# A change to a kernel

A Trainium2 kernel in raw Bass. Each change is traced through the code before it is run; then its result is given, and at the end why.

## The inputs

The reference program's inputs, by name, type and shape:

~~~text
L0_attn_x: float32 [8, 512, 128]
L0_attn_w_qkv: float32 [128, 384]
L0_attn_w_out: float32 [128, 128]
L0_ffn_router_w: float32 [7, 128]
L0_ffn_w_gate: float32 [7, 128, 512]
L0_ffn_w_up: float32 [7, 128, 512]
L0_ffn_w_down: float32 [7, 512, 128]
L0_ffn_sw_gate: float32 [1, 128, 512]
L0_ffn_sw_up: float32 [1, 128, 512]
L0_ffn_sw_down: float32 [1, 512, 128]
L1_attn_W_qkv: float32 [384, 128]
L1_attn_W_out: float32 [128, 128]
L1_ffn_gate_W: float32 [128, 8]
L1_ffn_gate_b: float32 [8]
L1_ffn_W1: float32 [8, 128, 256]
L1_ffn_b1: float32 [8, 256]
L1_ffn_W2: float32 [8, 256, 128]
L1_ffn_b2: float32 [8, 128]
L1_ffn_ln_gamma: float32 [128]
L1_ffn_ln_beta: float32 [128]
~~~

## The kernel

This version passes the check below. Parts that the changes do not touch are left out, as marked.

~~~python
import struct
from contextlib import ExitStack
import concourse.bass as bass
from concourse import mybir
F32 = mybir.dt.float32
BF16 = mybir.dt.bfloat16
U32 = mybir.dt.uint32
I32 = mybir.dt.int32
ALU = mybir.AluOpType
ACT = mybir.ActivationFunctionType
AX = mybir.AxisListType
P = 128
D = 128
S = 512
B = 8
NT = S // P
# ... lines 17 to 30 left out
EPS = 1e-5
# ... lines 32 to 138 left out
def attention(nc, X, const, w, scratch, causal, due=None, gate=None, routed=None):
# ... lines 140 to 142 left out
    U = 8 if causal else 10
    R = 2 if causal else NT + 1
# ... lines 145 to 154 left out
    with nc.cleanup_on_exit(), ExitStack() as ctx:
# ... lines 156 to 160 left out
        KS = sb("ks", [P, H, S], BF16)
        E = routed.E if causal else sb("e", [P, NE, 2 * S])
# ... lines 163 to 200 left out
        BOTH = sb("both", [P, 2, S])
# ... lines 202 to 204 left out
        ST = ctx.enter_context(nc.psum_tensor(L + "st", [P, 2, 2 * S], F32))
        SM = ctx.enter_context(nc.psum_tensor(L + "sm", [P, 2, S], F32))
        OA = ctx.enter_context(nc.psum_tensor(L + "oa", [P, S], F32))
        MI = ctx.enter_context(nc.psum_tensor(L + "mi", [P, S], F32))
        s_ones = sem("ones")
        s_pad = None if causal else sem("pad")
# ... lines 211 to 220 left out
        s_xt = sem("xt")
# ... lines 222 to 232 left out
        s_st = sem("st")
        s_ex = sem("ex")
        s_tri = sem("tri")
        s_pv = sem("pv")
        s_ev = sem("ev")
# ... lines 238 to 252 left out
        if causal:
            WG, WU, WD, XB, WS, YS, SOURCE, s_in = (routed.WG, routed.WU, routed.WD, routed.XB, routed.WS, routed.YS, routed.SOURCE,
# ... lines 255 to 257 left out
            UP = ST[:, :, :].rearrange("p i (w f) -> p i w f", w=2)
            TX, Y = OA[:, 0:P], MI[:, 0:D]
            s_out = [sem(f"out{q}") for q in range(RING0)]
            s_tx, s_rx, s_up, s_sg, s_h, s_y, s_ys = (sem(n) for n in ("stx", "srx", "sup", "ssg", "sh", "sy", "sys"))
# ... lines 262 to 272 left out
        if gate:
# ... lines 274 to 293 left out
            s_r = sem("gr")
# ... lines 295 to 300 left out
            s_sc = [sem(f"gsc{i}") for i in range(RING1)]
            s_pad = sem("gpad")
# ... lines 303 to 310 left out
        if gate:
            experts = Experts(nc, const, gate, sb, sem, s_r, s_gw, marks, ST, SM, OA, MI, QS, KS, E)
        SLOTS = B * NG
# ... lines 314 to 346 left out
        def slot(n):
# ... lines 348 to 405 left out
            for i in range(U):
# ... lines 407 to 411 left out
                if n and i < CUT and n + 1 < SLOTS:
                    top = [("smax", n + 1, AHEAD + sum(LATE[:i]) + j) for j in range(LATE[i])]
                if n and i >= CUT and n + 2 < SLOTS:
                    top = [("smax", n + 2, sum(EARLY[:i - CUT]) + j) for j in range(EARLY[i - CUT])]
                lead = 1 if causal else 0
                ev += top[:lead] + [("scores", n, i)] + top[lead:] + at.get(i, [])
# ... lines 418 to 424 stand in the diff
        order.append(("ready", 0))
        for n in range(SLOTS):
            order += slot(n)
        rest = [("pv", SLOTS - 1, r) for r in range(R)]
        rest += [("evac", SLOTS - 1), ("sel", SLOTS - 1), ("heads_T", B - 1), ("out_proj", B - 1)]
        if gate:
            b, q = B - 1, len(GROUPS) - 1
# ... lines 432 to 440 stand in the diff
            if b and (name == "values" or not causal):
                return MI[:, :]
            if causal and not b:
                return SM[:, int(name == "rot"), :]
            if name == "xT":
                return MI[:, :]
            if b >= 2:
                return ST[:, int(name == "rot"), S:2 * S]
# ... lines 449 to 464 left out
        def walk(eng, handlers):
            turn = -1
            for e in order:
                turn += e[0] in BANK
                if e[0] == "ready" and eng is nc.tensor:
                    if causal:
                        eng.wait_ge(s_rope, 8)
                    else:
                        eng.wait_ge(s_mark, NT)
                    eng.wait_ge(s_init, 2 * NV)
                    eng.wait_ge(s_ones, NONES)
                if e[0] not in handlers:
                    continue
                own = e[0] in ("proj", "rot", "values") and e[1] == 0
                if e[0] in BANK and eng is nc.tensor and turn and not own:
                    eng.wait_ge(*emptied(turn - 1))
                of = (e[1],) if e[0] in SEQ else (e[1], e[1] % NG, e[1] // NG)
                handlers[e[0]](*of, turn, *e[2:])
# ... lines 483 to 492 left out
        block = ctx.enter_context(nc.Block())
        @block.vector
        def _(dve):
# ... lines 496 to 550 left out
            def smax(n, g, b, turn, j):
                hs, t = j // NT, j % NT
                dve.wait_ge(s_sm, SMU * n + j + 1)
                if causal:
                    if j == 0 and n >= 2:
                        dve.wait_ge(s_ms, 4 * (n - 1))
                    t, first, heads = TILES[j]
# ... lines 558 to 599 left out
            def sel(n, g, b, turn):
# ... lines 601 to 634 left out
            def out_proj(b, turn):
# ... lines 636 to 642 left out
            def ones(b, turn, which, g=0):
# ... lines 644 to 646 left out
            def routed_block(i, turn):
# ... lines 648 to 666 left out
            def g_norm(b, turn):
# ... lines 668 to 685 left out
            def g_logits(b, turn):
# ... lines 687 to 692 left out
            def g_soft(q, turn, part):
                lo, hi = GROUPS[q]
                T = NT * (hi - lo)
# ... lines 696 to 702 left out
                def first(j):
# ... lines 704 to 725 left out
            def g_place(q, turn):
                lo, hi = GROUPS[q]
                T = NT * (hi - lo)
                dve.wait_ge(s_full, turns.index(("g_count", q)) + 1)
                base = gate.BASE[:, (q - 1) % 2]
                AT, EQ = gate.AT[:, :, 0:T, :], gate.EQ[:, :, 0:T, :]
                if q:
                    for b in range(*GROUPS[q - 1]):
                        dve.wait_ge(s_sc[b % RING1], 16 * NT * (b // RING1 + 1))
# ... lines 735 to 742 left out
            def g_early(q, turn, part):
# ... lines 744 to 746 left out
                if next(sooner[0], None):
                    marks["table", SOONER] = st.n
            def finish(b, turn):
                last = (len(GROUPS) - 1) % 2
                dve.wait_ge(s_gc, len(GROUPS))
                marks["padded"] = st(dve.tensor_copy, route.PAD[:, :, :], gate.BASE[:, last, :, :])
                for j in range(2):
                    st(dve.tensor_tensor, gate.COUNT[:, j, :], gate.BASE[:, last, j, :], const["base"], ALU.subtract)
                for _ in route.table(st, dve, 0, gate.COUNT[:, 0, :], USED1 - EARLY1):
# ... lines 756 to 766 stand in the diff
        @block.tensor
        def _(pe):
            def xT(b, turn):
                if not due and b == 0:
                    pe.wait_ge(s_c, 16)
# ... lines 772 to 776 left out
            def lend(b, side, second):
# ... lines 778 to 780 left out
                if b >= 2:
# ... lines 782 to 784 left out
                    pe.wait_ge(s_ex, U * n + 3 + second)
                    lent[second] = now + 1
            stage = [0, 0]
            def proj(b, turn, side):
                if not due and b == 0 and side == 0:
                    pe.wait_ge(s_w, 32)
                pe.wait_ge(s_xt, b + 1)
# ... lines 792 to 795 left out
            def rot(b, turn, side):
                pe.wait_ge(s_xt, b + 1)
# ... lines 798 to 800 left out
            def turn_rows(i):
                pe.wait_ge(s_in[i % QUEUE0], 16 * (i // QUEUE0) + 16)
                if i:
                    pe.wait_ge(s_rx, i)
                pe.transpose(TX, XB[:, i % QUEUE0, 0:D], const["ident"]).then_inc(s_tx, 1)
            loaded_words = {}
            def routed_block(i, turn):
# ... lines 808 to 842 left out
            def smax(n, g, b, turn, j):
# ... lines 844 to 854 left out
                if causal:
                    t, first, heads = TILES[j]
# ... lines 857 to 944 left out
            def sel(n, g, b, turn):
# ... lines 946 to 949 left out
            def heads_T(b, turn):
# ... lines 951 to 954 left out
            def out_proj(b, turn):
# ... lines 956 to 959 left out
            def g_turn(b, turn):
# ... lines 961 to 964 left out
            def g_logits(b, turn):
# ... lines 966 to 972 left out
            def g_count(q, turn):
                pe.wait_ge(s_r, marks["chosen", q])
                T = NT * (GROUPS[q][1] - GROUPS[q][0])
                route.count(pe, counted(T), s_full, 0, T)
            passes = experts.tensor(pe) if gate else ()
            def eblock(i, turn):
# ... lines 979 to 987 stand in the diff
            if gate:
                for _ in passes:
                    pass
        @block.scalar
        def _(act):
            def xT(b, turn):
                if b:
                    act.wait_ge(s_vs, NV * b)
                lay(turn, bank(b, "xT", 0), xnT[:, :], s_xt)
            def norm_rows(b, turn):
                if causal and b >= 2:
                    act.wait_ge(s_shift, b - 1)
                    act.wait_ge(s_xt, b)
# ... lines 1001 to 1028 left out
            def routed_block(i, turn):
# ... lines 1030 to 1063 left out
            def evac(n, g, b, turn):
# ... lines 1065 to 1086 left out
            def heads_T(b, turn):
# ... lines 1088 to 1090 left out
            def g_rows(b, turn):
                act.wait_ge(s_gsh, b + 1)
                room(act, b)
                for t in range(NT):
                    m = act.activation(ROWS[:, b % RING1 * NT + t, 0:D], X[:, b * NT + t, :], ACT.Identity,
                                       bias=gsh[:, b % 2, t:t + 1], scale=grs[:, b % 2, t:t + 1])
                m.then_inc(s_grow, 1)
                act.activation(ROWS[:, rows_of(b), IN_TOKEN].bitcast(U32), const["steps"][:, b * NT:(b + 1) * NT], ACT.Identity,
                               bias=const["row"]).then_inc(s_gtok, 1)
            def g_turn(b, turn):
                act.wait_ge(s_res, b + 1)
                lay(turn, MI[:, :], OT[:, :], s_gxt)
            def g_soft(q, turn, part):
                if part == 0:
# ... lines 1105 to 1115 stand in the diff
                    act.activation(ROWS[:, rows_of(b), IN_W0:IN_W0 + 2],
                                   route.BEST[:, :, k * NT:(k + 1) * NT].rearrange("p j t -> p t j"), ACT.Copy
                                   ).then_inc(s_gwt, 1)
            passes = experts.scalar(act) if gate else ()
# ... lines 1120 to 1130 stand in the diff
        @block.gpsimd
        def _(pool):
            def results(b, turn, t, j):
                if j and t == 0:
                    pool.wait_ge(s_yg[b % 4], 16 * 2 * NT * (b // 4) + (0 if b % 4 < 2 else 16 * NT))
                at = bass.IndirectOffsetOnAxis(ap=due[0][:, j, b * NT + t:b * NT + t + 1], axis=0)
                pool.indirect_dma_start(X[:, b * NT + t, :], None, due[1], at, compute_op=ALU.add
                                        ).then_inc(s_yg[b % 4], 16)
            def routed_block(i, turn):
# ... lines 1140 to 1218 left out
            def ones(b, turn, which, g=0):
# ... lines 1220 to 1250 left out
            def sel(n, g, b, turn):
# ... lines 1252 to 1269 left out
            def loads(part, turn):
                if part == 0:
# ... lines 1272 to 1276 left out
                    pool.memset(gate.B2[:, :, :], 0.0).then_inc(s_gb2, 1)
            def g_norm(b, turn):
# ... lines 1279 to 1281 left out
                pool.tensor_scalar(grs[:, b % 2, :], gmv[:, b % 2, :, 1], EPS, None, ALU.add).then_inc(s_gpow, 1)
# ... lines 1283 to 1285 left out
            def g_beta(b, turn):
# ... lines 1287 to 1293 left out
            def g_put(q, turn):
                pool.wait_ge(s_r, marks["placed", q])
# ... lines 1296 to 1298 left out
            def scatter(b, turn, t):
# ... lines 1300 to 1302 left out
                    pool.wait_ge(s_gtok, b + 1)
                    pool.wait_ge(s_gwt, b + 1)
                    pool.wait_ge(s_gnx, b + 1)
                k = (b - GROUPS[group_of(b)][0]) * NT + t
                at = bass.IndirectOffsetOnAxis(ap=route.IDX[:, 0, k:k + 1], axis=0)
# ... lines 1308 to 1317 stand in the diff
        @block.sync
        def _(sp):
            if not due:
                const["first"](sp, s_x, s_c, s_w)
                const["others"](sp)
            def parts_out(b, turn, side):
# ... lines 1324 to 1336 left out
            def stacks(b, turn, g):
                if b:
                    sp.wait_ge(s_st, U * (NG * (b - 1) + g + 1))
# ... lines 1340 to 1354 left out
            def routed_block(i, turn):
# ... lines 1356 to 1359 left out
            def ones(b, turn, which, g=0):
# ... lines 1361 to 1366 left out
            def rows(n, g, b, turn):
                sp.wait_ge(s_mr, n + 1)
                if n >= NG:
                    sp.wait_ge(s_st, U * (n - NG + 1))
# ... lines 1371 to 1373 left out
            def loads(part, turn):
# ... lines 1375 to 1378 left out
                if part == 1:
                    sp.dma_start(gate.W1[:, :, 0:F1], gate.w1.rearrange("e d h -> d e h")).then_inc(s_gw, 16)
                    sp.dma_start(gate.W1[:, :, F1:FW], gate.b1.rearrange("h (e c) -> h e c", c=HB1)).then_inc(s_gw, 16)
                    sp.wait_ge(s_gb2, 1)
                    sp.dma_start(gate.B2[0:1, :, :], gate.b2.rearrange("(a e) d -> a e d", a=1)).then_inc(s_gw, 16)
                    sp.dma_start(gate.GA[:, :], gate.gamma.partition_broadcast(P)).then_inc(s_gw, 16)
                    sp.wait_ge(s_gz, 3)
                    sp.dma_start(gate.rounds[0][SPARE * P:(SPARE + 1) * P], gate.ZE[:, 0:IN_ROW]).then_inc(s_gw, 16)
                    sp.dma_start(gate.rounds[1][SPARE * P:(SPARE + 1) * P], gate.ZE[:, :]).then_inc(s_gw, 16)
                if part == 2:
                    for side in range(2):
                        sp.wait_ge(s_pt[side], NPT * B)
# ... lines 1391 to 1411 stand in the diff
def constants():
    import numpy as np
    p = np.arange(P)
    big = np.float32(1e30)
    freqs = (1.0 / np.float32(10000.0) ** (np.arange(0, DH, 2, dtype=np.float32) / DH)).astype(np.float32)
    angle = np.outer(freqs[(p % DH) // 2], np.arange(S, dtype=np.float32)).astype(np.float32)
    marks = np.zeros((P, NT), np.float32)
    for i in range(SPLIT):
        marks[MR0 + i:MR0 + NT * SPLIT:SPLIT] = np.eye(NT)
    parts = {
# ... lines 1422 to 1436 left out
        "block": np.tile(np.arange(72, dtype=np.float32), (P, 1)),
# ... lines 1438 to 1443 left out
    at, n = {}, 0
    for name, a in parts.items():
        at[name] = (n, n + a.shape[1])
        n += a.shape[1]
    return np.concatenate([a.astype(np.float32) for a in parts.values()], axis=1), at
def setup(nc, ctx, c_dram, at, x_dram, X, w0qkv, w0out, w1qkv, w1out, w1rot, s_late):
    def sb(name, shape, dt=F32):
        return ctx.enter_context(nc.sbuf_tensor(name, shape, dt))
    const = {}
    C = sb("const", [P, c_dram.shape[1]])
# ... lines 1454 to 1457 left out
    W1 = sb("w1t", [P, 3 * D])
# ... lines 1459 to 1465 left out
    def others(sp):
# ... lines 1467 to 1470 left out
        sp.dma_start(W1[:, :], w1qkv).then_inc(s_late, 16)
# ... lines 1472 to 1474 left out
    def first(sp, s_x, s_c, s_w):
# ... lines 1476 to 1486 left out
NE1 = 8
F1 = 256
HB1 = F1 // P
ROUNDS = 2
BOOST = 0.5
TOP = 8
# ... lines 1493 to 1498 left out
DONE1 = 2 * NT * NE0
BLOCKS1 = 40
USED1 = 39
LATER = 11
# ... lines 1503 to 1511 stand in the diff
ROWS_PLAN = (("g_norm", 10), ("g_shift", 12), ("g_rows", 13), ("g_turn", 14), ("g_logits", 15), ("g_beta", 19))
PAIR_PLAN = ((("g_soft", 21, 0), ("g_soft", 22, 1), ("g_soft", 24, 2), ("g_soft", 27, 3), ("g_soft", 28, 4), ("g_soft", 30, 5), ("g_count", 33), ("g_place", 34), ("g_put", 37)), (39, 43, 47, 48, 48, 50, 53, 55))
SINGLE_PLAN = ((("g_soft", 20, 0), ("g_soft", 21, 1), ("g_soft", 22, 2), ("g_soft", 23, 3), ("g_soft", 25, 4), ("g_soft", 25, 5), ("g_count", 27), ("g_place", 26), ("g_put", 28)), (29, 30, 31, 31))
LOADS_PLAN = (36, 68, 228)
SOONER_GROUP = 2
# ... lines 1517 to 1519 left out
RING = 8
FARBITS = 13
FAR = 1 << FARBITS
FW = F1 + HB1
LOADED = 8
IN_XB = D
IN_TOKEN, IN_W0, IN_W1, IN_NEXT = range(2 * D, 2 * D + 4)
IN_ROW = 2 * D + 4
Z0 = IN_ROW
MID_ROW = Z0 + D
TT = B * NT
CAP = B * S + P
# ... lines 1532 to 1552 left out
class Routing:
    def __init__(self, nc, ctx, name, const, experts, together, blocks, tiles):
        def sb(n, shape, dt=F32):
            return ctx.enter_context(nc.sbuf_tensor(name + n, shape, dt))
        self.const, self.E, self.together, self.N, self.T = const, experts, together, blocks, tiles
# ... lines 1558 to 1563 left out
        self.HB = sb("HB", [P, self.sets, tiles, TOP], BF16)
# ... lines 1565 to 1567 left out
        self.PAD = sb("PAD", [P, self.sets, TOP], U32)
# ... lines 1569 to 1607 left out
    def count(self, pe, PO, sem, lo, hi):
        for i in range(self.sets):
            T = PO.shape[2] - 1
# ... lines 1611 to 1626 left out
    def table(self, st, dve, i, total, N):
        E, const = self.E, self.const
        if i == SOONER:
            st(dve.tensor_tensor, self.CNT[:, :], total, const["base"], ALU.subtract)
        else:
            st(dve.tensor_copy, self.CNT[:, :], total)
        st(dve.tensor_tensor, self.GT[:, :, :], self.CNT[:, :].rearrange("p (e a) -> p e a", a=1).broadcast_to(
            [P, TOP, TT]), across(const["steps"], [P, TOP, TT]), ALU.is_ge if i == SOONER else ALU.is_gt)
        if i == SOONER:
            yield
        st(dve.tensor_reduce, self.NB[:, :], self.GT[:, :, :], AX.X, ALU.add)
        if i == SOONER:
            st(dve.tensor_scalar, self.NB[:, :], self.NB[:, :], -1.0, None, ALU.add)
        elif i == 0:
            st(dve.tensor_tensor, self.NB[:, :], self.NB[:, :], self.TAKEN[:, :], ALU.subtract)
        st(dve.tensor_tensor, self.SQ[:, :, :], across(self.NB[:, :], [P, TOP, TOP]),
           const["upto"].rearrange("p (a e) -> p a e", a=TOP), ALU.mult)
        st(dve.tensor_reduce, self.END[:, :], self.SQ[:, :, :], AX.X, ALU.add)
        st(dve.tensor_tensor, self.BEG[:, :], self.END[:, :], self.NB[:, :], ALU.subtract)
        yield
        st(dve.tensor_tensor, self.K[:, :], const["base_block"], self.BEG[:, :], ALU.subtract)
        if i == SOONER:
            st(dve.tensor_scalar, self.TAKEN[:, :], self.BEG[:, :], -1.0, float(N), ALU.mult, ALU.add)
            st(dve.scalar_tensor_tensor, self.TAKEN[:, :], self.TAKEN[:, :], 0.0, self.NB[:, :], ALU.max, ALU.min)
            yield
        elif i == 0:
            st(dve.tensor_tensor, self.K[:, :], self.K[:, :], self.TAKEN[:, :], ALU.add)
        shape = [P, N, E]
        block = const["block"][:, 0:N].rearrange("p (j a) -> p j a", a=1).broadcast_to(shape)
        GE, ON, RJ = (x[:, 0:N, 0:E] for x in (self.GE, self.ON, self.RJ))
        st(dve.tensor_tensor, GE, block, across(self.END[:, 0:E], shape), ALU.is_ge)
        yield
        st(dve.tensor_tensor, ON, block, across(self.BEG[:, 0:E], shape), ALU.is_ge)
        st(dve.tensor_tensor, ON, ON, GE, ALU.subtract)
        yield
        st(dve.tensor_tensor, RJ, block, across(self.K[:, 0:E], shape), ALU.add)
        st(dve.tensor_tensor, RJ, RJ, ON, ALU.mult)
        yield
        EJ, RB = self.ER[:, 0, 0:N], self.ER[:, 1, 0:N]
        st(dve.tensor_reduce, EJ, GE, AX.X, ALU.add)
        st(dve.tensor_scalar, EJ, EJ, float(TOP - 1), None, ALU.min)
        yield
        st(dve.tensor_reduce, RB, RJ, AX.X, ALU.add)
        st(dve.scalar_tensor_tensor, RB, GE[:, :, E - 1], float(SPARE), RB, ALU.mult, ALU.add)
        n = st(dve.tensor_copy, self.TAB[:, i, :, 0:N], self.ER[:, :, 0:N])
        yield n
class Routed:
    def __init__(self, nc, ctx, const, rows, results):
        def sb(name, shape, dt=F32):
            return ctx.enter_context(nc.sbuf_tensor("a" + name, shape, dt))
        self.rows, self.results = rows, results
# ... lines 1678 to 1685 left out
        at = QUEUE0 * OUT_ROW
        self.XB = self.ROWS[:, 0:at].rearrange("p (q n) -> p q n", n=OUT_ROW)
        self.WS = self.ROWS[:, at:at + 4 * F0].rearrange("p (i w f) -> p i w f", i=2, w=2)
        self.YS = const["w0"][:, :].rearrange("p (q d) -> p q d", d=D)
        self.s_in = [nc.alloc_semaphore(name=f"ain{q}") for q in range(QUEUE0)]
def route_and_share(nc, X, const, routed, SLOT, rows_dram, router, gate, up, down, sgate, sup, sdown):
    WG = routed.WG.rearrange("p (e f) -> p e f", e=NX0)
    WU = routed.WU.rearrange("p (e f) -> p e f", e=NX0)
    WD = routed.WD.rearrange("p (e c d) -> p e c d", e=NX0, c=HB0)
    SOURCE, XB, s_in = routed.SOURCE, routed.XB, routed.s_in
    with nc.cleanup_on_exit(), ExitStack() as ctx:
        def sb(name, shape, dt=F32):
            return ctx.enter_context(nc.sbuf_tensor("a" + name, shape, dt))
        def sem(name):
            return nc.alloc_semaphore(name="a" + name)
        def ps(name, shape):
            return ctx.enter_context(nc.psum_tensor("a" + name, shape, F32))
        route = Routing(nc, ctx, "a", const, NE0, True, BLOCKS0, TT)
        RT = sb("rt", [P, NE0])
        ROWS = sb("rows", [P, 2, TT, OUT_ROW])
        XT = sb("xT", [P, B * S])
# ... lines 1707 to 1713 left out
        BLOCK = sb("block", [P, 2, TT])
        TOKEN = sb("token", [P, 2, TT])
        HL = sb("hl", [P, RING, P])
        HB = sb("hb", [P, RING, BLOCKS0])
# ... lines 1718 to 1722 left out
        HT = sb("ht", [P, 3, S])
        G = ps("g", [P, 2, S])
        U = ps("u", [P, 2, S])
        Y = ps("y", [P, NT * D])
# ... lines 1727 to 1730 left out
        PO = ps("po", [P, S])
        WORDS = PO[:, S - BLOCKS0:S]
        PO = PO[:, 0:(TT + 1) * TOP].rearrange("p (a t e) -> p a t e", a=1, e=TOP)
# ... lines 1734 to 1736 left out
        s_first = sem("first")
# ... lines 1738 to 1744 left out
        s_xt = sem("xt")
        s_rb = sem("rb")
        s_r = sem("r")
# ... lines 1748 to 1753 left out
        s_rows = sem("rows")
        s_gu = sem("gu")
        s_sg = sem("sg")
        s_h = sem("h")
        s_y = sem("y")
# ... lines 1759 to 1761 left out
        marks = {}
# ... lines 1763 to 1836 left out
        def walk(handlers):
            for event in events():
                if event[0] in handlers:
                    handlers[event[0]](*event[1:])
        block = ctx.enter_context(nc.Block())
# ... lines 1842 to 1920 left out
                st(dve.tensor_tensor, route.ON[:, :, :], const["block"][:, 0:BLOCKS0].rearrange("p (j a) -> p j a", a=1)
                   .broadcast_to(shape), across(route.END[:, :], shape), ALU.is_equal)
# ... lines 1923 to 1939 left out
                    dve.tensor_scalar(HB[:, m % RING, :], const["block"][:, 0:BLOCKS0], BLOCK[:, j, t:t + 1], TOKEN[:, j, t:t + 1],
                                      ALU.is_equal, ALU.mult).then_inc(s_hb, 1)
            def hidden(n):
                dve.wait_ge(s_sg, n + 1)
                if n > 2:
                    dve.wait_ge(s_y, n - 2)
                dve.tensor_tensor(HT[:, n % 3, :], SG[:, n % 2, :], U[:, n % 2, :], ALU.mult).then_inc(s_h, 1)
# ... lines 1947 to 1977 left out
        def _(pe):
# ... lines 1979 to 1997 left out
            def count(h):
# ... lines 1999 to 2035 left out
        def _(act):
            def rows(b, j):
                act.wait_ge(s_sh, b + 1)
                for t in range(NT):
                    m = act.activation(ROWS[:, j, b * NT + t, 0:D], X[:, b * NT + t, :], ACT.Identity,
                                       bias=shift[:, b, t:t + 1], scale=rstd[:, b, t:t + 1])
# ... lines 2042 to 2080 left out
class Gate:
    def __init__(self, nc, ctx, const, routed, rounds, goals, gate_w, gate_b, w1, b1, w2, b2, gamma, beta):
        def sb(name, shape, dt=F32):
            return ctx.enter_context(nc.sbuf_tensor("b" + name, shape, dt))
        self.rounds, self.goals, self.gate_w, self.gate_b, self.w1, self.b1, self.w2, self.b2, self.gamma, self.beta = (
            rounds, goals, gate_w, gate_b, w1, b1, w2, b2, gamma, beta)
        self.LATE = routed.LATE
        self.W1 = routed.LATE[:, 0:NE1 * FW].rearrange("p (e f) -> p e f", e=NE1)
        self.W2 = sb("w2", [P, NE1, HB1, D])
        self.B2 = routed.LATE[:, NE1 * FW:NE1 * (FW + D)].rearrange("p (e d) -> p e d", e=NE1)
# ... lines 2091 to 2095 left out
        self.ZE = sb("ze", [P, MID_ROW])
        self.BASE = sb("base", [P, 2, 2, TOP])
        self.COUNT = sb("count", [P, 2, TOP])
        self.AT = sb("at", [P, 2, 2 * NT, TOP])
        self.EQ = sb("eq", [P, 2, 2 * NT, TOP])
        self.route = Routing(nc, ctx, "b", const, NE1, False, BLOCKS1, 2 * NT)
    def sums(self):
        return self.LATE[:, NE1 * (FW + D):NE1 * (FW + 2 * D)].rearrange("p (i s) -> p i s", i=2)
    def early(self):
        both = self.W2[:, :, :, :].rearrange("p e c d -> p (e c d)").rearrange("p (k s n) -> p k s n", k=2, s=2)
# ... lines 2106 to 2109 left out
class Experts:
    def __init__(self, nc, const, gate, sb, sem, s_r, s_gw, marks, ST, SM, OA, MI, QS, KS, E):
        self.nc, self.const, self.gate, self.goals, self.marks = nc, const, gate, gate.goals, marks
        self.s_r, self.s_gw = s_r, s_gw
        K = self.K = 8
        stacks = [x[:, :, :].rearrange("p h s -> p (h s)").bitcast(F32) for x in (QS, KS)]
# ... lines 2116 to 2118 left out
        ends = [0]
        for n in (2 * P, 3 * FW, 2 * HB1 * P):
            ends.append(ends[-1] + n)
        self.XT = flat[:, ends[0]:ends[1]].rearrange("p (i n) -> p i n", i=2)
        self.WS = flat[:, ends[1]:ends[2]].rearrange("p (i n) -> p i n", i=3)
        self.HT = flat[:, ends[2]:ends[3]].rearrange("p (i c n) -> p i c n", i=2, c=HB1)
        self.stats = sb("bstats", [P, 4, 6])
        self.mv = sb("bmv", [P, K, 2])
        self.std = sb("bstd", [P, K])
        self.rstd = sb("brstd", [P, K])
# ... lines 2129 to 2136 stand in the diff
        self.s_h = [sem(f"bsh{c}") for c in range(HB1)]
        self.s_bo, self.s_pad = sem("bsbo"), sem("bspad")
        self.s_bn, self.s_mv, self.s_sd, self.s_rs, self.s_u, self.s_o, self.s_eps, self.s_root = (
            sem("bs" + n) for n in ("bn", "mv", "sd", "rs", "u", "o", "eps", "root"))
    def R(self, i, lo, hi):
        x, at = self.places[i % QUEUE1]
        return x[:, at + lo:at + hi]
    def z0(self, i):
        return self.R(i, Z0, Z0 + D)
# ... lines 2146 to 2152 stand in the diff
            self.gate.route.TAB[0:1, table, k, i:min(i + LOADED, count)], engines=[engine], min_val=0, max_val=below - 1,
            skip_runtime_bounds_check_because="the table is a sum of one-hot terms over experts and regions, clamped"
        )[1]
    def experts(self, engine, segment, i):
        return self.loaded(engine, segment, 0, i, NE1)
# ... lines 2158 to 2185 stand in the diff
            j, k = i - 1, i - 2
# ... lines 2187 to 2193 stand in the diff
                dve.scalar_tensor_tensor(self.z0(m), self.z0(m), mv[:, k % K, 0:1], self.gate.GA[:, :], ALU.subtract,
                                         ALU.mult).then_inc(self.s_u, 1)
            if j < N:
                dve.wait_ge(self.s_z, n + 1)
                dve.bn_stats(stats[:, j % 4, :], self.z0(n)).then_inc(self.s_bn, 1)
# ... lines 2199 to 2204 left out
            if i > 1:
                dve.wait_ge(self.s_rs, k + 1)
                dve.scalar_tensor_tensor(self.z0(m), self.z0(m), rstd[:, k % K:k % K + 1], self.R(m, IN_XB, IN_XB + D),
                                         ALU.mult, ALU.add).then_inc(self.s_o, 1)
    def sync(self, sp):
        Q = QUEUE1
        rows, route = self.gate.rounds, self.gate.route
        for segment in SEGMENTS:
            first, count, table, r = segment
            width = MID_ROW if r else IN_ROW
            for i in range(count):
                n = first + i
                if i % LOADED == 0:
                    if i == 0:
                        sp.wait_ge(self.s_r, self.marks["table", table])
                    regions = self.loaded(mybir.EngineType.SP, segment, 1, i, 1 << RBITS)
                if i == 0 and r:
                    sp.wait_ge(self.s_pad, 16 * NE1)
                    for q in range(Q):
                        sp.wait_ge(self.s_out[q], 16 * len(range(q, first, Q)))
# ... lines 2225 to 2227 left out
                sp.dma_start(self.R(n, 0, width), rows[r][bass.ds(at, P)]).then_inc(self.s_in[n % Q], 16)
                if table == 0 and i % 3 == 2 and i // 3 < NE1:
                    at = sp.value_load(route.PAD[0:1, 1, i // 3:i // 3 + 1], min_val=0, max_val=TOP * CAP - P)
                    sp.dma_start(rows[1][bass.ds(at, P)], self.gate.ZE[:, :]).then_inc(self.s_pad, 16)
            if table == SOONER:
                yield
        for q in range(Q):
            sp.wait_ge(self.s_out[q], 16 * len(range(q, ROUNDS * USED1, Q)))
    def tensor(self, pe):
        N, Q, HB = USED1, QUEUE1, HB1
        XT, WS, HT, UP, Y = self.XT, self.WS, self.HT, self.UP, self.Y
# ... lines 2239 to 2248 stand in the diff
            for i in range(count + 1):
                n = first + i
# ... lines 2251 to 2281 stand in the diff
                n = first + i
                if i + 1 < count:
                    j = n + 1
                    if (i + 1) % LOADED == 0:
                        known = self.experts(mybir.EngineType.Activation, segment, i + 1)
                    if j > 2:
                        act.wait_ge(self.s_y, j - 2)
                    act.copy(WS[:, j % 3, :], W1[:, bass.ds(known[(i + 1) % LOADED] * FW, FW)])
                    if i < 0 and r:
                        act.wait_ge(self.s_eps, 1)
                        act.activation(self.root[:, :], eps[:, :], ACT.Sqrt, bias=eps[:, :]).then_inc(self.s_root, 1)
                    act.wait_ge(self.s_tx, j + 1)
                    act.copy(XT[:, j % 2, :], self.TX(j)).then_inc(self.s_xt, 1)
                if 0 <= i < count:
                    act.wait_ge(self.s_up, n + 1)
                    for c in range(0 if r else 1, HB):
                        act.activation(HT[:, n % 2, c, :], UP[:, n % 2, c, 0:P], ACT.Relu, bias=self.bias(n, c)
                                       ).then_inc(self.s_h[c], 1)
                if r and 0 <= i - 2 < count:
                    j = i - 2
# ... lines 2302 to 2315 stand in the diff
                pool.wait_ge(self.s_bo, i + 1)
            to = IN_TOKEN if r else IN_NEXT
            at = bass.IndirectOffsetOnAxis(ap=self.R(n, to, to + 1).bitcast(U32), axis=0)
# ... lines 2319 to 2324 stand in the diff
    with ExitStack() as ctx:
        X = ctx.enter_context(nc.sbuf_tensor("X", [P, B * NT, D], F32))
        s_late = nc.alloc_semaphore(name="late")
        const, attn0, attn1 = setup(nc, ctx, c, at, x, X, w0qkv, w0out, w1qkv, w1out, w1rot, s_late)
        parts = nc.dram_tensor("qk_parts", [2, 2, COPIES[1] * DH, H, S], BF16).ap()
        attention(nc, X, const, attn0, parts, False)
        rows = nc.dram_tensor("rows_0", [2 * B * S, OUT_ROW], F32).ap()
        results = nc.dram_tensor("results_0", [BLOCKS0 * P, D], F32).ap()
        slots = ctx.enter_context(nc.sbuf_tensor("slots", [P, 2, TT], U32))
        rounds = [nc.dram_tensor(f"rows_{i + 1}", [ROWS1, n], F32).ap() for i, n in enumerate((IN_ROW, MID_ROW))]
# ... lines 2335 to 2343 left out
def kernel(**inputs):
# ... lines 2345 to 2351 left out
    turned = np.ascontiguousarray(arrays["L1_attn_W_qkv"].T)
# ... lines 2353 to 2361 left out
    result = run_bass_kernel_spmd(nc, [arrays], core_ids=[0])
    return result.results[0]["out"]
~~~

## The check

Each version is built for the chip and then run in the instruction-level simulator with its race detector on. The run must end, and the outputs must be finite and agree with the reference within bounds. A version can fail by a data race, a semaphore race, a deadlock, NaN or inf, wrong values, a read of memory that it has not written, or a refusal by the build. The simulator fills memory that was never written with NaN and refuses most reads of bytes that still belong to an earlier tile. The race detector takes semaphore waits and drains, with what follows from them, as order. Queue order serves between TensorE's matmuls and transposes, except in the row-tile case below; on another engine it does not order a compute instruction's write after an earlier compute instruction's read, whatever the distance. It also counts as data races, when nothing orders them, two engines on one PSUM bank and 32-partition quadrant, reads included; two matmuls from different row tiles of one tiling mode into one bank and quadrant; and two Pool instructions in which different Q7 cores both read or both write the same 16 partitions, the cores being counted from each operand's start partition. A wait on an engine's compute instruction covers its earlier compute instructions. Most reads of SBUF or PSUM bytes last written under another tensor's name are refused, padding included.

## Change 1, to the kernel above

~~~diff
--- before.py
+++ after.py
@@ -418,7 +418,7 @@
             return ev
         SEQ = {"block", "pow", "cast", "ones", "marks", "fill", "results", "early", "norm_stats", "norm_rows", "xT", "proj", "rot", "join", "part1", "left1", "part2", "left2",
                "parts_out", "stacks", "values", "vcopy", "heads_T", "out_proj", "loads", "g_norm", "g_shift", "g_rows", "g_turn",
-               "eblock", "g_early", "g_logits", "g_beta", "g_soft", "g_count", "g_place", "g_put", "scatter", "finish"}
+               "eblock", "eloads", "esum", "g_early", "g_logits", "g_beta", "g_soft", "g_count", "g_place", "g_put", "scatter", "finish"}
         BANK = {"xT", "values", "rows", "sel", "heads_T", "out_proj", "g_turn", "g_logits", "g_count"}
         BANK |= set() if causal else {"proj"}
         order = list(prologue_c() if causal else PROLOGUE_W)
@@ -432,9 +432,10 @@
             rest += [("g_norm", b), ("g_shift", b), ("g_rows", b), ("g_turn", b), ("g_logits", b), ("g_beta", b)]
             rest += [("g_soft", q, part) for part in range(6)] + [("g_count", q), ("g_place", q), ("g_put", q)]
             rest += [("scatter", b, t) for t in range(NT)] + [("finish", 0)]
-            for name, i in AMONG:
+            for name, *among in AMONG:
                 k = [e[0] for e in rest].index(name)
-                rest.insert(k, ("eblock", i))
+                rest[k:k] = among
+            rest += [("esum", i) for i in range(EARLY1)]
         order += [e for e in rest if e not in order]
         turns = [e for e in order if e[0] in BANK]
         def bank(b, name, which):
@@ -756,11 +757,11 @@
                     pass
                 marks["table", 0] = st.n
             passes = experts.vector(dve, st) if gate else ()
-            def eblock(i, turn):
+            def esum(i, turn):
                 next(passes)
             walk(dve, dict(block=routed_block, cast=cast, ones=ones, norm_stats=norm_stats, norm_rows=norm_rows, proj=proj, rot=rot, join=join, left1=left1, left2=left2, smax=smax, maxima=maxima,
                            sel=sel, out_proj=out_proj, g_norm=g_norm, g_shift=g_shift, g_logits=g_logits, g_soft=g_soft,
-                           g_place=g_place, finish=finish, g_early=g_early, eblock=eblock))
+                           g_place=g_place, finish=finish, g_early=g_early, esum=esum))
             if gate:
                 for _ in passes:
                     pass
@@ -979,9 +980,8 @@
                 if i == 0:
                     pe.wait_ge(s_ex, U * SLOTS)
                     pe.wait_ge(s_mx, SMU * SLOTS)
+                    pe.wait_ge(s_ev, SLOTS)
                     pe.wait_ge(s_gw, 16 * 7)
-                if i == 1:
-                    pe.wait_ge(s_ev, SLOTS)
                 next(passes)
             walk(pe, dict(block=routed_block, xT=xT, proj=proj, rot=rot, values=values, smax=smax, rows=rows, scores=scores, pv=pv,
                           sel=sel, heads_T=heads_T, out_proj=out_proj, g_turn=g_turn, g_logits=g_logits, g_count=g_count, eblock=eblock))
@@ -1105,11 +1105,6 @@
                     T = NT * (GROUPS[q][1] - GROUPS[q][0])
                     act.wait_ge(s_r, marks["less", q])
                     act.activation(route.V[:, 0:T, :], route.V[:, 0:T, :], ACT.Exp).then_inc(s_gex, 1)
-            def finish(b, turn):
-                act.wait_ge(s_r, marks["padded"])
-                for e in range(1, NE1, 2):
-                    at = act.value_load(route.PAD[0:1, 0, e:e + 1], min_val=0, max_val=TOP * CAP - P)
-                    act.dma_start(gate.rounds[0][bass.ds(at, P)], gate.ZE[:, 0:IN_ROW]).then_inc(s_pad, 16)
             def g_put(q, turn):
                 act.wait_ge(s_r, marks["chosen", q])
                 for k, b in enumerate(range(*GROUPS[q])):
@@ -1120,11 +1115,11 @@
             def eblock(i, turn):
                 if i == 0:
                     act.wait_ge(s_gw, 16 * 7)
-                    act.wait_ge(s_pv, R * SLOTS - 1)
+                    act.wait_ge(s_pv, R * SLOTS)
                 next(passes)
             walk(act, dict(block=routed_block, norm_rows=norm_rows, xT=xT, proj=proj, part1=part1, part2=part2, values=values, marks=ring_marks, maxima=maxima,
                            rows=rows, scores=scores, evac=evac, heads_T=heads_T, g_rows=g_rows, g_turn=g_turn, g_soft=g_soft,
-                           g_put=g_put, finish=finish, eblock=eblock))
+                           g_put=g_put, eblock=eblock))
             if gate:
                 for _ in passes:
                     pass
@@ -1308,10 +1303,10 @@
                 pool.indirect_dma_start(gate.rounds[0], at, ROWS[:, b % RING1 * NT + t, :], None
                                         ).then_inc(s_sc[b % RING1], 16)
             passes = experts.pool(pool) if gate else ()
-            def eblock(i, turn):
+            def esum(i, turn):
                 next(passes)
             walk(pool, dict(block=routed_block, pow=power, proj=proj, ones=ones, results=results, early=early, fill=fill, norm_rows=norm_rows, join=join, left1=left1, left2=left2, vcopy=vcopy, sel=sel, maxima=maxima, scores=scores,
-                            loads=loads, g_norm=g_norm, g_beta=g_beta, g_put=g_put, scatter=scatter, eblock=eblock))
+                            loads=loads, g_norm=g_norm, g_beta=g_beta, g_put=g_put, scatter=scatter, esum=esum))
             if gate:
                 for _ in passes:
                     pass
@@ -1391,21 +1386,22 @@
                     sp.dma_start(gate.W2[:, :, :, :], gate.w2.rearrange("e (c h) d -> h e c d", h=P)).then_inc(s_gw, 16)
             def finish(b, turn):
                 sp.wait_ge(s_r, marks["padded"])
-                for e in range(0, NE1, 2):
-                    at = sp.value_load(route.PAD[0:1, 0, e:e + 1], min_val=0, max_val=TOP * CAP - P)
+                ends = nc.values_load_multi_w_load_instructions(
+                    route.PAD[0:1, 0, 0:NE1], engines=[mybir.EngineType.SP], min_val=0, max_val=TOP * CAP - P,
+                    skip_runtime_bounds_check_because="a region's start and the count of its rows, at most CAP - P")[1]
+                for at in ends:
                     sp.dma_start(gate.rounds[0][bass.ds(at, P)], gate.ZE[:, 0:IN_ROW]).then_inc(s_pad, 16)
                 sp.wait_ge(s_gw, 16 * 7)
                 for i in range(RING1):
                     sp.wait_ge(s_sc[i], 16 * NT * len(range(i, B, RING1)))
                 sp.wait_ge(s_pad, 16 * NE1)
             passes = experts.sync(sp) if gate else ()
-            def eblock(i, turn):
-                if i == 0:
-                    sp.wait_ge(s_st, U * SLOTS)
-                    for b in range(GROUPS[SOONER_GROUP][1] - RING1, GROUPS[SOONER_GROUP][1]):
-                        sp.wait_ge(s_sc[b % RING1], 16 * NT * (b // RING1 + 1))
-                    next(passes)
-            walk(sp, dict(block=routed_block, parts_out=parts_out, ones=ones, stacks=stacks, rows=rows, loads=loads, finish=finish, eblock=eblock))
+            def eloads(i, turn):
+                sp.wait_ge(s_st, U * SLOTS)
+                for b in range(GROUPS[SOONER_GROUP][1] - RING1, GROUPS[SOONER_GROUP][1]):
+                    sp.wait_ge(s_sc[b % RING1], 16 * NT * (b // RING1 + 1))
+                next(passes)
+            walk(sp, dict(block=routed_block, parts_out=parts_out, ones=ones, stacks=stacks, rows=rows, loads=loads, finish=finish, eloads=eloads))
             if gate:
                 for _ in passes:
                     pass
@@ -1503,9 +1499,9 @@
 SOON1 = 4
 QUEUE1 = 16
 SOONER = 2
-EARLY1 = 10
-AMONG = (("evac", 0), ("sel", 1), ("heads_T", 2), ("out_proj", 3), ("g_norm", 4), ("g_norm", 5), ("g_rows", 6), ("g_turn", 7),
-         ("g_logits", 8), ("g_logits", 9), ("g_logits", 10))
+EARLY1 = 12
+AMONG = (("sel", ("eloads", 0)), ("out_proj", ("eblock", 0)), ("g_norm", ("eblock", 1), ("eblock", 2)),
+         ("g_count", ("eblock", 3)), ("scatter", *(("eblock", i) for i in range(4, EARLY1 + 2))))
 SEGMENTS = ((0, EARLY1, SOONER, 0), (EARLY1, USED1 - EARLY1, 0, 0), (USED1, USED1, 1, 1))
 RING1 = 3
 GROUPS = ((0, 2), (2, 4), (4, 6), (6, 7), (7, 8))
@@ -2129,8 +2125,11 @@
         self.eps = sb("beps", [P, 1])
         self.root = sb("broot", [P, 1])
         self.UP = ST[:, :, :].rearrange("p i (c s) -> p i c s", c=HB1)
+        self.UP_EARLY = ST[:, :, 0:HB1 * P].rearrange("p i (c s) -> p i c s", c=HB1)
         self.turned = (SM[:, 0, 0:P], MI[:, 0:P])
-        self.Y = (SM[:, 1, 0:D], OA[:, 0:D])
+        self.turned_early = (SM[:, 0, 0:P], SM[:, 1, 0:P])
+        self.sums = (SM[:, 1, 0:D], OA[:, 0:D])
+        self.sums_early = [x[:, k * D:(k + 1) * D] for x in (ST[:, 0, S:2 * S], ST[:, 1, S:2 * S], OA) for k in range(NT)]
         self.s_in = [sem(f"bin{q}") for q in range(QUEUE1)]
         self.s_out = [sem(f"bout{q}") for q in range(QUEUE1)]
         self.s_tx, self.s_xt, self.s_up, self.s_y, self.s_z = (sem("bs" + n) for n in ("tx", "xt", "up", "y", "z"))
@@ -2146,7 +2145,9 @@
     def bias(self, i, c):
         return self.WS[:, i % 3, F1 + c:F1 + c + 1]
     def TX(self, n):
-        return self.turned[0 if n < EARLY1 else n % 2]
+        return (self.turned_early if n < EARLY1 else self.turned)[n % 2]
+    def Y(self, n):
+        return self.sums_early[n] if n < EARLY1 else self.sums[n % 2]
     def loaded(self, engine, segment, k, i, below):
         _, count, table, _ = segment
         return self.nc.values_load_multi_w_load_instructions(
@@ -2158,28 +2159,25 @@
     def vector(self, dve, st):
         Q, K = QUEUE1, self.K
         HT, UP, Y, mv, stats, std, rstd = self.HT, self.UP, self.Y, self.mv, self.stats, self.std, self.rstd
-        for first, count, table, r in SEGMENTS[:2]:
-            later = None
-            if table != SOONER:
-                dve.memset(self.eps[:, :], EPS).then_inc(self.s_eps, 1)
-                later = self.gate.route.table(st, dve, 1, self.gate.COUNT[:, 1, :], USED1)
-            for i in range(count + 1):
-                n = first + i
-                if later:
-                    next(later, None)
-                if i < count:
-                    dve.wait_ge(self.s_up, n + 1)
-                    dve.tensor_scalar(HT[:, n % 2, 0, :], UP[:, n % 2, 0, 0:P], self.bias(n, 0), 0.0, ALU.add,
-                                      ALU.max).then_inc(self.s_h[0], 1)
-                if i > 0:
-                    j = n - 1
-                    x, y = self.R(j, 0, D), Y[j % 2]
-                    dve.wait_ge(self.s_y, j + 1)
-                    dve.scalar_tensor_tensor(self.z0(j), y, self.R(j, IN_W0, IN_W0 + 1), x, ALU.mult, ALU.add
-                                             ).then_inc(self.s_z, 1)
-                    dve.scalar_tensor_tensor(x, y, BOOST, x, ALU.mult, ALU.add).then_inc(self.s_bo, 1)
-                if table == SOONER:
-                    yield
+        def weigh(j):
+            x, y = self.R(j, 0, D), Y(j)
+            dve.wait_ge(self.s_y, j + 1 if j >= EARLY1 else min(NT * (j // NT + 1), EARLY1))
+            dve.scalar_tensor_tensor(self.z0(j), y, self.R(j, IN_W0, IN_W0 + 1), x, ALU.mult, ALU.add
+                                     ).then_inc(self.s_z, 1)
+            dve.scalar_tensor_tensor(x, y, BOOST, x, ALU.mult, ALU.add).then_inc(self.s_bo, 1)
+        for j in range(EARLY1):
+            weigh(j)
+            yield
+        dve.memset(self.eps[:, :], EPS).then_inc(self.s_eps, 1)
+        later = self.gate.route.table(st, dve, 1, self.gate.COUNT[:, 1, :], USED1)
+        for n in range(EARLY1, USED1 + 1):
+            next(later, None)
+            if n < USED1:
+                dve.wait_ge(self.s_up, n + 1)
+                dve.tensor_scalar(HT[:, n % 2, 0, :], UP[:, n % 2, 0, 0:P], self.bias(n, 0), 0.0, ALU.add,
+                                  ALU.max).then_inc(self.s_h[0], 1)
+            if n > EARLY1:
+                weigh(n - 1)
         self.marks["table", 1] = st.n
         N = USED1
         for i in range(1, N + 2):
@@ -2187,7 +2185,7 @@
             n, m = N + j, N + k
             if j < N:
                 dve.wait_ge(self.s_y, n + 1)
-                dve.scalar_tensor_tensor(self.z0(n), Y[n % 2], self.R(n, IN_W1, IN_W1 + 1), self.z0(n), ALU.mult, ALU.add
+                dve.scalar_tensor_tensor(self.z0(n), Y(n), self.R(n, IN_W1, IN_W1 + 1), self.z0(n), ALU.mult, ALU.add
                                          ).then_inc(self.s_z, 1)
             if i > 1:
                 dve.wait_ge(self.s_mv, k + 1)
@@ -2239,10 +2237,35 @@
         _, W2, B2 = self.gate.flat()
         def turn_rows(n):
             pe.wait_ge(self.s_in[n % Q], 16 * (n // Q) + 16)
-            if 0 < n < EARLY1:
-                pe.wait_ge(self.s_xt, n)
             pe.transpose(self.TX(n), self.R(n, 0, D), self.const["ident"]).then_inc(self.s_tx, 1)
-        for segment in SEGMENTS:
+        def hidden(n, up):
+            pe.wait_ge(self.s_xt, n + 1)
+            for c in range(HB):
+                m = pe.matmul(up[:, n % 2, c, 0:P], WS[:, n % 3, c * P:(c + 1) * P], XT[:, n % 2, :], start=True, stop=True)
+            m.then_inc(self.s_up, 1)
+        def result(j, e):
+            pe.matmul(Y(j), self.const["ones"], B2[:, bass.ds(e * D, D)], start=True, stop=False)
+            for c in range(HB):
+                pe.wait_ge(self.s_h[c], j + 1)
+                m = pe.matmul(Y(j), HT[:, j % 2, c, :], W2[:, bass.ds(e * HB * D + c * D, D)],
+                              start=False, stop=(c == HB - 1))
+            m.then_inc(self.s_y, 1)
+        pe.wait_ge(self.s_r, self.marks["table", SOONER])
+        known = self.experts(mybir.EngineType.PE, SEGMENTS[0], 0)
+        turn_rows(0)
+        turn_rows(1)
+        yield
+        for n in range(EARLY1 + 1):
+            if n < EARLY1:
+                hidden(n, self.UP_EARLY)
+            if n > 0:
+                if n - 1 and (n - 1) % LOADED == 0:
+                    known = self.experts(mybir.EngineType.PE, SEGMENTS[0], n - 1)
+                result(n - 1, known[(n - 1) % LOADED])
+            if n + 2 < EARLY1:
+                turn_rows(n + 2)
+            yield
+        for segment in SEGMENTS[1:]:
             first, count, table, r = segment
             pe.wait_ge(self.s_r, self.marks["table", table])
             turn_rows(first)
@@ -2251,31 +2274,43 @@
                 if i + 1 < count:
                     turn_rows(n + 1)
                 if i < count:
-                    pe.wait_ge(self.s_xt, n + 1)
-                    for c in range(HB):
-                        m = pe.matmul(UP[:, n % 2, c, 0:P], WS[:, n % 3, c * P:(c + 1) * P], XT[:, n % 2, :],
-                                      start=True, stop=True)
-                    m.then_inc(self.s_up, 1)
+                    if n in (EARLY1, EARLY1 + 1):
+                        pe.wait_ge(self.s_bo, min(NT * (1 + n % 2), EARLY1))
+                    hidden(n, UP)
                 if i > 0:
                     j = n - 1
                     if (i - 1) % LOADED == 0:
                         known = self.experts(mybir.EngineType.PE, segment, i - 1)
-                    e = known[(i - 1) % LOADED]
-                    if j > 1:
+                    if j > EARLY1:
                         pe.wait_ge(self.s_z if j - 2 >= N else self.s_bo, j - 1)
-                    pe.matmul(Y[j % 2], self.const["ones"], B2[:, bass.ds(e * D, D)], start=True, stop=False)
-                    for c in range(HB):
-                        pe.wait_ge(self.s_h[c], j + 1)
-                        m = pe.matmul(Y[j % 2], HT[:, j % 2, c, :], W2[:, bass.ds(e * HB * D + c * D, D)],
-                                      start=False, stop=(c == HB - 1))
-                    m.then_inc(self.s_y, 1)
-                if table == SOONER:
-                    yield
+                    result(j, known[(i - 1) % LOADED])
     def scalar(self, act):
         K, HB = self.K, HB1
         XT, WS, HT, UP, mv, std, eps = self.XT, self.WS, self.HT, self.UP, self.mv, self.std, self.eps
         W1, _, _ = self.gate.flat()
-        for segment in SEGMENTS:
+        def fetch(j, known):
+            if j > 2:
+                act.wait_ge(self.s_h[HB - 1], j - 2)
+            act.copy(WS[:, j % 3, :], W1[:, bass.ds(known[j % LOADED] * FW, FW)])
+            act.wait_ge(self.s_tx, j + 1)
+            act.copy(XT[:, j % 2, :], self.TX(j)).then_inc(self.s_xt, 1)
+        act.wait_ge(self.s_r, self.marks["table", SOONER])
+        known = self.experts(mybir.EngineType.Activation, SEGMENTS[0], 0)
+        fetch(0, known)
+        fetch(1, known)
+        yield
+        for n in range(EARLY1):
+            act.wait_ge(self.s_up, n + 1)
+            for c in range(HB):
+                act.activation(HT[:, n % 2, c, :], self.UP_EARLY[:, n % 2, c, :], ACT.Relu, bias=self.bias(n, c)
+                               ).then_inc(self.s_h[c], 1)
+            if n + 2 < EARLY1:
+                if (n + 2) % LOADED == 0:
+                    known = self.experts(mybir.EngineType.Activation, SEGMENTS[0], n + 2)
+                fetch(n + 2, known)
+            yield
+        yield
+        for segment in SEGMENTS[1:]:
             first, count, table, r = segment
             act.wait_ge(self.s_r, self.marks["table", table])
             for i in range(-1, count + 2):
@@ -2302,14 +2337,10 @@
                     act.wait_ge(self.s_mv, j + 1)
                     act.activation(std[:, j % K:j % K + 1], mv[:, j % K, 1:2], ACT.Sqrt, bias=eps[:, :]
                                    ).then_inc(self.s_sd, 1)
-                if table == SOONER and 0 <= i <= count:
-                    yield
     def pool(self, pool):
         N = USED1
         for n in range(ROUNDS * N):
             r, i = divmod(n, N)
-            if n <= EARLY1:
-                yield
             if r:
                 pool.wait_ge(self.s_o, i + 1)
             else:
@@ -2319,6 +2350,8 @@
             pool.indirect_dma_start(self.goals[r], at, self.z0(n) if r else self.R(n, 0, MID_ROW), None,
                                     bounds_check=B * S - 1 if r else ROWS1 - 1, oob_is_err=False
                                     ).then_inc(self.s_out[n % QUEUE1], 16)
+            if n < EARLY1:
+                yield
 def build(nc, c, x, w0qkv, w0out, router, gate, up, down, sgate, sup, sdown, w1qkv, w1out, gate_w, gate_b, w1, b1, w2, b2,
           gamma, beta, w1rot, out):
     at = constants()[1]
~~~

### Trace

1. Hunks in order.
- `SEQ` gains `eloads`, `esum`.
- `AMONG` entries are spliced before the named event; 12 `esum` events go at the end of `rest`.
- DVE and Pool step their generators on `esum`.
- PE `eblock(0)` now also waits `s_ev >= SLOTS`; ACT `eblock(0)` waits `s_pv >= R * SLOTS`.
- ACT `finish` is removed; SP issues all 8 pad DMAs on `s_pad`.
- SP `eloads` replaces SP `eblock`.
- `EARLY1` = 12, so `SEGMENTS` = (0,12), (12,27), (39,39).
- New PSUM views `UP_EARLY`, `turned_early`, `sums_early`, and `Y(n)`.
- `vector`, `tensor`, `scalar`: new early loops; `hidden`, `result`, `fetch`, `weigh`. `pool` yields after its DMA.

2. Banks. `ST` is [P, 2, 1024] fp32, 4 banks: a=`ST[:,0,0:512]`, b=`ST[:,0,512:]`, c, d likewise. `UP_EARLY[:, n%2]` lies in a or c, both halves in one bank. `UP[:, i, c]` has s=512: even n uses a, b; odd n uses c, d. `sums_early` 0..3 in b, 4..7 in d, 8..11 in `OA`; 12 entries for indices 0..11. `turned_early` uses `SM[:,0]` and `SM[:,1]`.

3. Yield counts. Events are `eblock` 0..13, 14 calls. PE yields 1 + 13 = 14; ACT yields 1 + 12 + 1 = 14. DVE and Pool yield 12 each for 12 `esum`. `eblock k` on PE runs n=k-1: `hidden(n)`, `result(n-1)`, `turn_rows(n+2)`. No generator runs short.

4. Early `TX`. `turn_rows` lost `s_xt >= n`. `turn_rows(n+2)` writes the bank of `TX(n)` after `hidden(n)` waited `s_xt >= n+1`, the increment on ACT's copy of `TX(n)`. For n=9, `turn_rows(11)` follows `s_xt >= 10`. Closed. ACT's write of `XT[:, (n+2)%2]` follows `s_up >= n+1`, which covers PE's read in `hidden(n)`.

5. Early `UP_EARLY`. `hidden(n+2)` rewrites the bank ACT read at n. It waits `s_xt >= n+3`, raised by `fetch(n+2)`, which ACT issues after the two activations of n; a wait on an engine's compute instruction covers its earlier compute instructions. Closed.

6. Early `WS`. `fetch(j)` writes slot `j % 3`, last read by `hidden(j-3)` and by ACT's own bias reads for j-3. It waits `s_h[1] >= j-2`, the last activation of block j-3, which itself followed `s_up >= j-2`. For j=3: `s_h[1] >= 1`. Closed.

7. Early `HT`. ACT writes `HT[:, n%2]` after `s_up >= n+1`. The earlier reader is `result(n-2)`. PE order: step n-1 issues `hidden(n-1)`, `result(n-2)`; step n issues `hidden(n)`. The Trainium skill, TensorE page, states that matmuls start and end in program order, so the increment on `hidden(n)` covers `result(n-2)`. `s_h[0]` is raised 12 times by ACT, then by DVE from n=12 behind `s_up >= 13`, which follows `result(11)` and its wait `s_h[0] >= 12`. The increments are ordered.

8. `weigh` against PE writes. j=0..3 wait `s_y >= 4`, j=4..7 `s_y >= 8`, j=8..11 `s_y >= 12`: each bank is complete before DVE reads it. `start=True` of `result(1)` clears bits of bank b after group 0 has ended; the Trainium skill, PSUM page, says only bits are cleared, not data. `weigh` also overwrites `x = R(j,0,D)`, read by `turn_rows(j)`, which is earlier than `result(j)` on PE.

9. Does `result(8)` into `OA` meet the old user? `s_ev >= SLOTS` at `eblock 0` covers `evac`. `SM` and `ST` are covered by `s_mx` and `s_ex`. `MI` is untouched by the early blocks. The bodies of `sel` and of `counted(T)`, which `g_count` uses, and the alias of `XT/WS/HT` onto `E` are left out; `g_count` of the last group falls between `eblock 3` and 4, and its bank cannot be read off the printed lines.

10. Entry to segment 1, n=12. `turn_rows(12)` writes `turned[0]` = `SM[:,0]`, last read as `TX(10)`; `s_xt >= 12` in `hidden(11)` covers it. `turn_rows(13)` writes `MI`, whose last reader lies in attention lines that are left out; PE has waited `marks["table", 0]`, set in DVE's `finish` after `s_gc`. `hidden(12, UP)` writes a, b after `s_bo >= 4` (weigh 3 done). `hidden(13, UP)` writes c, d after `s_bo >= 8` (weigh 7 done). ACT's reads of a and c ended before `s_h[1] >= 12`, waited in `result(11)`.

11. `Y` in segment 1. `result(12)` writes `sums[0]` = `SM[:,1]` with no `s_bo` wait; its last reader was ACT's copy of `TX(11)`, covered by `s_xt >= 12`. `result(13)` writes `OA[:,0:128]` after `s_bo >= 12`, i.e. `weigh(11)`. `result(14)` waits `s_bo >= 13`, `weigh(12)`. Counts stay in step since DVE runs weigh 0..11 and then 12 onward.

12. ACT entry to segment 1. i=-1, j=12: `s_y >= 10`, then write `WS[:, 0]`. Last readers of slot 0 are `hidden(9)` and ACT's bias reads for n=9. `s_y >= 10` is `result(9)`, which waited `s_h[c] >= 10`. Closed. j=13: `s_y >= 11` covers n=10. `XT[:, 0]` for j=12 was read by `hidden(10)`; `s_tx >= 13` follows it on PE. DVE's write of `HT[:,0,0]` for n=12 follows `s_up >= 13`, after `result(10)`. ACT reads bank b while DVE reads bank a or d; b was released by `s_bo >= 4` through `s_up >= 13`.

13. Deadlock. `eloads` stands before `sel`, waits for scatters of groups up to `SOONER_GROUP` and `marks["table", SOONER]`, all earlier events, then issues 12 loads into 16 slots. PE and ACT early loops depend only on each other, SP and that mark; DVE and Pool do not step until after `finish`. ACT `eblock 3` needs `hidden(2)`, issued in PE `eblock 3`, before `g_count`; ACT's `g_soft` Exp precedes it. `g_put` precedes `eblocks` 4..13, so Pool's `scatter` is not held. PE segment 1 needs `s_bo`, which DVE raises in `esum` after `s_y >= 12`, reached at `eblock 13`. Pool `esum i` waits `s_bo >= i+1`. No cycle appears.

14. SP `finish`. Eight DMAs of 16 reach `16 * NE1` = 128. The removed ACT block carried only its wait on `marks["padded"]`, which SP keeps. Does a pad write to `rounds[0]` meet an early load? Early blocks are full ones (`NB` less 1, `is_ge`), below the padded ends. Eight loaded registers match `LOADED` = 8 on SP; liveness in the builder is not shown. `table(..., N)` with 27 matches `USED1 - EARLY1`; the N passed for `SOONER` is left out. With 3072 rows over 8 experts, at least 17 full blocks exist against 12.

15. Weighing. Every new access in the printed lines closes on a wait. The riskiest is `hidden(12/13, UP)` writing banks b and d while DVE reads `sums_early`; `pe.wait_ge(self.s_bo, min(NT * (1 + n % 2), EARLY1))` closes it. Remaining doubt lies in the unprinted bank of `counted` and the body of `sel`. The forecast is a pass.

Verdict before the run: it passes the check (chance of passing: 72 in 100).

### Result

The version passed the check. It also gave the right result on a Trainium2 chip.

## Why change 1 passed

A near version failed with a data race:

~~~text
PsumBankConflict: PSUM bank conflict (core 0): PE WRITE(cst) and the earlier DVE READ(cst) both use PSUM bank 1, partitions 0-31, and nothing orders them: the earlier instruction is DVE instruction #2300 and engine PE is only synchronized with DVE instructions through #2298.
Prior Instruction I-14834 : DVE TensorScalarPtr out=[dt.float32@cqs_set:[[4096, 128], [1, 128]]] in=[dt.float32@cst_set+512:[[2048, 128], [1, 128]], 0.5, dt.float32@cqs_set:[[4096, 128], [1, 128]]] op0=AluOpType.mult reverse0=False op1=AluOpType.add reverse1=False apply_transpose=False is_tensor_scalar_addr=False is_scalar_tensor_tensor=True is_tensor_tensor_scan=False negate_second_output=False  update:S[cbsbo]++1
[cut]
~~~

From that version to this one:

~~~diff
--- before.py
+++ after.py
@@ -436,5 +436,5 @@
                 k = [e[0] for e in rest].index(name)
                 rest[k:k] = among
-            rest += [("esum", i) for i in range(SUMMED, EARLY1)]
+            rest += [("esum", i) for i in range(EARLY1)]
         order += [e for e in rest if e not in order]
         turns = [e for e in order if e[0] in BANK]
@@ -1501,6 +1501,5 @@
 SOONER = 2
 EARLY1 = 12
-SUMMED = 1
-AMONG = (("sel", ("eloads", 0)), ("out_proj", ("eblock", 0)), ("g_norm", ("eblock", 1), ("eblock", 2)), ("g_logits", ("esum", 0)),
+AMONG = (("sel", ("eloads", 0)), ("out_proj", ("eblock", 0)), ("g_norm", ("eblock", 1), ("eblock", 2)),
          ("g_count", ("eblock", 3)), ("scatter", *(("eblock", i) for i in range(4, EARLY1 + 2))))
 SEGMENTS = ((0, EARLY1, SOONER, 0), (EARLY1, USED1 - EARLY1, 0, 0), (USED1, USED1, 1, 1))
@@ -2163,5 +2162,5 @@
         def weigh(j):
             x, y = self.R(j, 0, D), Y(j)
-            dve.wait_ge(self.s_y, j + 1)
+            dve.wait_ge(self.s_y, j + 1 if j >= EARLY1 else min(NT * (j // NT + 1), EARLY1))
             dve.scalar_tensor_tensor(self.z0(j), y, self.R(j, IN_W0, IN_W0 + 1), x, ALU.mult, ALU.add
                                      ).then_inc(self.s_z, 1)
~~~

The weakest place is the packing of four early results into one PSUM bank. `sums_early` 0..3 share `ST[:, 0, S:2 * S]`, 4..7 share `ST[:, 1, S:2 * S]`, and 8..11 share `OA`. The check's rule, which the Trainium skill (PSUM — Partial Sum Buffer) also states for the chip, is that two engines on one bank and quadrant collide even on disjoint columns. The message agrees.

The line that holds is `dve.wait_ge(self.s_y, j + 1 if j >= EARLY1 else min(NT * (j // NT + 1), EARLY1))`. It waits for 4, 8 or 12, so every `result` into a bank ends before `weigh` reads it.

The near version waited only `j + 1` and ran `("esum", 0)` before `g_logits`. I-14834 reads `cst_set+512` with scalar 0.5 and raises `cbsbo`: the `BOOST` instruction of `weigh(0)`. The PE write is not printed; it is likely `result(1)` in `eblock` 3, into the next 128 columns of bank 1.

The wider wait and the move belong together. A count of 4 needs `eblock` 5, which follows `g_count`, so an early `esum` 0 would likely deadlock (not run).

The original kernel has the same `BOOST` line; there each `Y[j % 2]` had its own bank and PE waited on `s_bo` before rewriting it.

The trace in hindsight. The forecast was right. Step 8 decided it: the waits 4, 8 and 12 close the conflict that the near version shows. Step 15 ranked `hidden(12/13, UP)` as the riskiest access; its `s_bo` waits of 4 and 8 are right, but the near run points at step 8. 

Steps 9, 10 (the last reader of `MI`), 13 (the earlier events behind `eloads`) and 14 (3072 rows, the N for `SOONER`, register liveness) rested on left-out lines. The pass settles these doubts for the check's inputs, including the bank of `counted(T)` and the body of `sel`, and the chip run also gave the right result.

To carry over. When a change packs several matmul results into one PSUM bank, check that the reader waits for the last write into that bank, not only for its own columns, or that PE waits for the reader before it writes into that bank again. Then check that the reader stands late enough in the event order for that count to be reachable.
